# A change to a kernel

A Trainium2 kernel in Tile. Each change is traced through the code before it is run; then its result is given, and at the end why.

## The inputs

From the reference program:

~~~python
kernel_name = 'mk_gnn_resnorm_d2_gnn_r32_04fd47'
~~~

The reference program's inputs, by name, type and shape:

~~~text
x: float32 [3125, 128]
src: int32 [100000]
dst: int32 [100000]
edge_attr_16: float32 [100000, 16]
edge_type_4: int32 [100000]
L0_gnn_W: float32 [128, 128]
L0_gnn_b: float32 [128]
L1_gnn_rel_emb: float32 [4, 8]
L1_gnn_W_l: float32 [4, 128, 512]
L1_gnn_b_l: float32 [4, 512]
L1_gnn_W_r: float32 [4, 128, 512]
L1_gnn_b_r: float32 [4, 512]
L1_gnn_W_e: float32 [4, 24, 512]
L1_gnn_att: float32 [4, 4, 128]
L1_gnn_bias: float32 [4, 128]
L1_gnn_gate: float32 [4]
L1_gnn_g1: float32 [128]
L1_gnn_bt1: float32 [128]
L1_gnn_g2: float32 [128]
L1_gnn_bt2: float32 [128]
L1_gnn_Wf1: float32 [128, 256]
L1_gnn_bf1: float32 [256]
L1_gnn_Wf2: float32 [256, 128]
L1_gnn_bf2: float32 [128]
~~~

## The kernel

This version passes the check below. Parts that the changes do not touch are left out, as marked.

~~~python
from contextlib import ExitStack
import concourse.bass as bass
import concourse.tile as tile
from concourse import mybir
from concourse.bass import ds
from concourse.masks import make_identity
from concourse._compat import with_exitstack
F32 = mybir.dt.float32
I32 = mybir.dt.int32
U16 = mybir.dt.uint16
BF16 = mybir.dt.bfloat16
AF = mybir.ActivationFunctionType
OP = mybir.AluOpType
AX = mybir.AxisListType
ENG = mybir.EngineType
PSUM = bass.MemoryType.PSUM
DRAM = bass.MemoryType.DRAM
P = 128
# ... lines 19 to 21 left out
R = 4
H = 4
HC = H * F
# ... lines 25 to 33 left out
NT = (E + NK * (P - 1)) // P
NTC = -(-NT // P)
PW = 2 + DE
TW = HC + H
BIG = 1.0e30
# ... lines 39 to 43 left out
def general(ctx: ExitStack, tc: tile.TileContext, a, out):
# ... lines 45 to 47 left out
    dram = ctx.enter_context(tc.tile_pool(name="dram", bufs=1, space=DRAM))
# ... lines 49 to 54 left out
        return bass.AP(tensor=src.tensor, offset=src.offset, ap=[[0, parts], [1, n]])
# ... lines 56 to 69 left out
    with tc.tile_pool(name="srt", bufs=1) as srt, tc.tile_pool(name="srt2", bufs=3) as srt2, \
            tc.tile_pool(name="srtp", bufs=1, space=PSUM) as srtp:
# ... lines 72 to 100 left out
        nc.vector.scalar_tensor_tensor(key_b, blk, float(R), typ_i, op0=OP.mult, op1=OP.add)
# ... lines 102 to 196 left out
    edges = ctx.enter_context(tc.tile_pool(name="edges", bufs=1))
    sp = edges.tile([P, NT, PW], F32, name="sp")
    nc.sync.dma_start(sp, sorted_d.rearrange("(p t) w -> p t w", p=P))
    def src_of(t):
        return bass.IndirectOffsetOnAxis(ap=sp[:, t, 0:1].bitcast(I32), axis=0)
    h_all = edges.tile([NB, NBLK, F], F32, name="h_all")
    with tc.tile_pool(name="l0c", bufs=1) as l0c, tc.tile_pool(name="l0", bufs=4) as l0, \
            tc.tile_pool(name="l0p", bufs=4, space=PSUM) as l0p:
# ... lines 205 to 240 left out
    with tc.tile_pool(name="m0c", bufs=1) as m0c, tc.tile_pool(name="m0", bufs=3) as m0, \
            tc.tile_pool(name="m0p", bufs=2, space=PSUM) as m0p:
# ... lines 243 to 248 left out
        for b in range(NBLK):
# ... lines 250 to 255 left out
            lb = nc.values_load(last0_i[0:1, b:b + 1], engines=[ENG.SP], min_val=0, max_val=NT,
# ... lines 257 to 289 left out
    with tc.tile_pool(name="tbc", bufs=1) as tbc, tc.tile_pool(name="tb", bufs=2) as tb, \
            tc.tile_pool(name="tbp", bufs=2, space=PSUM) as tbp:
# ... lines 292 to 301 left out
        with nc.allow_non_contiguous_dma(reason="32 values"):
# ... lines 303 to 322 left out
        for b in range(NBLK):
# ... lines 324 to 327 left out
            row = tb.tile([NB, R, TW], F32, name="row")
# ... lines 329 to 336 left out
    with tc.tile_pool(name="at", bufs=3) as at, tc.tile_pool(name="atp", bufs=1, space=PSUM) as atp:
        T = {}
        accp = at.tile([NB, TW], F32, name="acc1", bufs=4)
# ... lines 340 to 384 left out
        def stage_d(t):
# ... lines 386 to 389 left out
            tm = at.tile([NB, H], F32, name="tm")
# ... lines 391 to 422 left out
            acc = at.tile([NB, TW], F32, name="acc1", bufs=4)
# ... lines 424 to 438 left out
    with tc.tile_pool(name="fc", bufs=1) as fc, tc.tile_pool(name="fw", bufs=1) as fw, \
            tc.tile_pool(name="fp", bufs=2, space=PSUM) as fp:
        def row(name, n, parts=NB):
# ... lines 442 to 468 left out
        with nc.allow_non_contiguous_dma(reason="256 values"):
# ... lines 470 to 558 left out
WA = 32
WQ = 64
TT = 784
TR = 112
TC = TT // TR
GT = 8
NGR = TT // GT
NQ = TT // 4
NP = 3200
NB2 = NP // P
NPW = NP + WQ
XW = HC + H
RW = 4 * P + 2
LO = -1.0e28
class Ordered:
    def __init__(self, tc, engine):
        self.tc, self.engine, self.last = tc, engine, None
    def __getattr__(self, name):
        f = getattr(self.engine, name)
        def issue(*args, **kw):
            ins = f(*args, **kw)
            if self.last is not None:
                self.tc.add_manual_dep(ins.ins, self.last,
                                       mybir.DependencyInfo(mybir.DependencyClass.NoSync, mybir.DependencyReason.DATA),
                                       reason="order of issue")
# ... lines 584 to 586 left out
def behind(b):
    return min(NQ, -(-int(TT * (P * (b + 1) / N) ** 0.5 + 6) // 4))
UD, ND, SHI = 52, 240, NB2
# ... lines 590 to 605 left out
def windows(ctx: ExitStack, tc: tile.TileContext, a, out, flag):
    nc = tc.nc
    cst = ctx.enter_context(tc.tile_pool(name="cst", bufs=1))
    dram = ctx.enter_context(tc.tile_pool(name="fdram", bufs=1, space=DRAM))
    S = {}
    seg_d = S["seg_d"] = dram.tile([TT, P], BF16, name="seg_d")
# ... lines 612 to 617 stand in the diff
    ident = cst.tile([P, P], F32, name="f_ident")
    loc_e = cst.tile([P, TT], BF16, name="loc_e")
    src_e = S["xli_e"] = cst.tile([P, TT], I32, name="src_e")
    typ_e = cst.tile([P, TT], BF16, name="typ_e")
    d0_i = S["d0_i"] = cst.tile([1, TT], I32, name="d0_i")
    tb = S["tb"] = cst.tile([16, 2 * TT + 1], BF16, name="tb")
    tk = S["tk"] = cst.tile([16, 2 * TT], BF16, name="tk")
    ns2 = S["ns2"] = cst.tile([16, 2 * TT], BF16, name="ns2")
    iw = cst.tile([P, P], F32, name="iw")
# ... lines 627 to 634 stand in the diff
    make_identity(nc, ident)
    nc.gpsimd.iota(iw, pattern=[[1, P]], base=0, channel_multiplier=0, allow_small_or_imprecise_dtypes=True)
    nc.gpsimd.iota(pid, pattern=[[0, 1]], base=0, channel_multiplier=1)
    nc.gpsimd.iota(ir, pattern=[[1, R]], base=0, channel_multiplier=0, allow_small_or_imprecise_dtypes=True)
    def bcast(src, n, parts):
        return bass.AP(tensor=src.tensor, offset=src.offset, ap=[[0, parts], [1, n]])
    def of_tile(t, col):
        return bass.IndirectOffsetOnAxis(ap=col[:, t:t + 1], axis=0)
# ... lines 643 to 646 left out
    def onehot8(pool, g, w, ve=nc.vector):
        o = pool.tile([P, GT, w], F32, name="oh")
        ve.tensor_tensor(o, loc_e[:, g * GT:(g + 1) * GT].unsqueeze(2).to_broadcast([P, GT, w]),
                         iw[:, :w].unsqueeze(1).to_broadcast([P, GT, w]), op=OP.is_equal)
        return o
    def ints(pool, name, op, v, op2=None, v2=None):
        t = pool.tile([P, 1], I32, name=name)
        nc.vector.tensor_scalar(t, pid, v, v2, op0=op, op1=op2) if op2 else \
            nc.vector.tensor_scalar(t, pid, v, None, op0=op)
        f = pool.tile([P, 1], F32, name=name + "f")
        nc.vector.tensor_copy(f, t)
# ... lines 658 to 663 stand in the diff
        dc_i = l0c.tile([1, UD], I32, name="dc_i")
        ic = l0c.tile([P, 12 * SHI], BF16, name="ic")
        il = l0c.tile([P, P], BF16, name="il")
        pool = Ordered(tc, nc.gpsimd)
        def gather(t):
            pool.indirect_dma_start(out=xg[:, t % XG, :F], out_offset=None, in_=a["x"], in_offset=of_tile(t, src_e))
        with tc.tile_pool(name="pr", bufs=1) as pr, tc.tile_pool(name="prp", bufs=2, space=PSUM) as prp:
# ... lines 671 to 698 left out
            thr = pr.tile([1, NQ], F32, name="thr")
            nc.vector.memset(thr, 0.0)
            for b in range(NB2):
                if behind(b) < NQ:
# ... lines 703 to 709 left out
            nc.vector.tensor_copy(il, iw)
# ... lines 711 to 726 left out
            for k, t1 in ((2, 4 * UP), (4, 4 * UQ)):
# ... lines 728 to 730 left out
                nc.vector.tensor_tensor(df, v0[:, :, 0:1].to_broadcast([TC, TR // k, k]), v0, op=OP.subtract)
# ... lines 732 to 734 left out
            rfl = pr.tile([16, 3, TT], F32, name="rfl")
            nc.sync.dma_start(rfl.rearrange("p i t -> p (i t)"),
                              bass.AP(tensor=fl_d.tensor, offset=fl_d.offset, ap=[[0, 16], [1, 3 * TT]]))
# ... lines 738 to 742 left out
            nc.vector.tensor_tensor(loc, dst, wt.unsqueeze(2).to_broadcast([TR, TC, P]), op=OP.subtract)
            to_e(loc_e, loc)
            lastt = E // P
            assert E - lastt * P == 32
            nc.vector.memset(loc_e[32:64, lastt:], -1.0)
            nc.vector.memset(loc_e[64:, lastt:], -1.0)
            nc.vector.memset(loc_e[:, lastt + 1:], -1.0)
            nc.vector.tensor_copy(d0_i, rB[0:1])
# ... lines 751 to 758 stand in the diff
            rm = pr.tile([TR, TC, RW], BF16, name="rm")
            b, k, f, l = (rm[:, :, o:o + P] for o in (0, P + 2, 2 * P + 2, 3 * P + 2))
            nc.vector.memset(k[:, :, 0:1], 0.0)
            nc.vector.tensor_tensor(k[:, :, 1:], dst[:, :, 1:], dst[:, :, :P - 1], op=OP.is_equal)
            nc.vector.tensor_scalar(b, k, 1.0, BIG, op0=OP.subtract, op1=OP.mult)
            nc.vector.memset(rm[:, :, P:P + 2], -BIG)
            nsr = pr.tile([TR, TC], F32, name="nsr")
            nc.vector.tensor_tensor(nsr, dst[:, :, 0], dst[:, :, P - 1], op=OP.not_equal)
            nc.vector.tensor_tensor(src, dst, dst[:, :, 0:1].to_broadcast([TR, TC, P]), op=OP.is_equal)
            nc.vector.tensor_tensor(f, src, nsr.unsqueeze(2).to_broadcast([TR, TC, P]), op=OP.mult)
            nc.vector.tensor_tensor(l, dst, dst[:, :, P - 1:].to_broadcast([TR, TC, P]), op=OP.is_equal)
# ... lines 770 to 772 left out
            sj = pr.tile([1, TT], F32, name="sj")
            def count(j, n):
                nc.vector.tensor_reduce(bad[0:1, j:j + 1], sj[:, :n], AX.X, OP.add)
            for j, (w, x, y) in enumerate((
                    (W, rF[0:1], rL[0:1]), (WQ - WW + 1, rF4[:, :, 0], rF4[:, :, 3]),
# ... lines 778 to 786 left out
            nc.vector.tensor_tensor(sj[:, :TT - 1], rF[0:1, 1:], rL[0:1, :TT - 1], op=OP.is_lt)
            count(5, TT - 1)
            nc.vector.tensor_tensor(sj[:, :NGR - 2], rF[0:1, 2 * GT::GT], rL[0:1, GT - 1:TT - 2 * GT:GT], op=OP.is_le)
            count(6, NGR - 2)
            nc.vector.tensor_tensor(sj[:, :NQ], rF4[:, :, 0], thr, op=OP.is_lt)
            count(7, NQ)
# ... lines 793 to 795 left out
            nc.vector.tensor_reduce(bs, bp, AX.X, OP.add)
            nc.vector.tensor_scalar(flag, bs, 0.0, None, op0=OP.is_gt)
            lk = pr.tile([16, TT, 2], F32, name="lk")
            nc.vector.memset(lk[:, 0, 0:1], 0.0)
            nc.vector.tensor_tensor(lk[:, 1:, 0], rF[:, 1:], rL[:, :TT - 1], op=OP.is_equal)
            nc.vector.tensor_tensor(lk[:, :, 1], rF, rL, op=OP.is_equal)
            lkf = lk.rearrange("p t i -> p (t i)")
            nc.vector.tensor_scalar(tb[:, :2 * TT], lkf, 1.0, BIG, op0=OP.subtract, op1=OP.mult)
            nc.vector.memset(tb[:, 2 * TT:], -BIG)
# ... lines 805 to 808 left out
        with tc.tile_pool(name="m0c", bufs=1) as m0c, tc.tile_pool(name="l0", bufs=2) as l0, \
                tc.tile_pool(name="l0e", bufs=1) as l0e, tc.tile_pool(name="m0", bufs=2) as m0, \
                tc.tile_pool(name="l0p", bufs=1, space=PSUM) as l0p, \
                tc.tile_pool(name="m0p", bufs=1, space=PSUM) as m0p:
            pe, ve, act, sp = (Ordered(tc, e) for e in (nc.tensor, nc.vector, nc.scalar, nc.sync))
            jobs = {}
            def at_step(s, eng, f):
                jobs.setdefault((s, eng), []).append(f)
# ... lines 817 to 819 left out
            arow = l0e.tile([R * H, F], F32, name="arow")
# ... lines 821 to 824 left out
            fb = wl.rearrange("p r w -> p (r w)")[:, :TT]
# ... lines 826 to 828 left out
            ones = l0e.tile([P, P], F32, name="fones")
            nc.vector.memset(ones, 1.0)
            p2 = l0e.tile([P, 2], F32, name="p2")
            p1_ = ints(l0e, "p1_", OP.logical_shift_right, 1)
            for i in range(2):
                nc.vector.tensor_scalar(p2[:, i:i + 1], p1_, float(i), None, op0=OP.is_equal)
# ... lines 835 to 840 stand in the diff
                        p0 = r * 2 * DE + i * DE
                        sp.dma_start(we[p0:p0 + DE], a["L1_gnn_W_e"][r, 0:DE, :])
                        sp.dma_start(attr[p0:p0 + DE], bcast(a["L1_gnn_att"][r], HC, DE))
                sp.dma_start(arow, a["L1_gnn_att"].rearrange("r h c -> (r h) c"))
            def load_table_weights():
                sp.dma_start(w0, a["L0_gnn_W"])
                sp.dma_start(b0, bcast(a["L0_gnn_b"], F, P))
                sp.dma_start(wl[:, :, :HC], a["L1_gnn_W_l"].rearrange("r f h -> f r h"))
                sp.dma_start(wr, a["L1_gnn_W_r"].rearrange("r f h -> f r h"))
                with nc.allow_non_contiguous_dma(reason="32 values"):
                    sp.dma_start(cr[0:DR, :], a["L1_gnn_rel_emb"].rearrange("r d -> d r"))
            def edge_weights():
                act.activation(weh, we, AF.Copy)
                ve.tensor_sub(wel, we, weh.bitcast(F32))
                ve.tensor_mul(attr, attr, we)
                v2 = l0e.tile([P, H], F32, name="v2")
                ve.tensor_reduce(v2, attr.rearrange("p (h c) -> p h c", h=H), AX.X, OP.add)
# ... lines 858 to 880 stand in the diff
                n = row.shape[-1]
                hi = m0.tile([1, 2, XW], F32R, name="xh", bufs=3)
                act.activation(hi[:, 0, :n], row, AF.Copy)
                ve.tensor_sub(hi[:, 1, :n], row, hi[:, 0, :n].bitcast(F32))
                for i in range(2):
                    sp.dma_start(cbl[p0 + i:p0 + i + 1, r, :n].bitcast(F32), hi[:, i, :n].bitcast(F32))
            def linear_weights(r):
                def f():
                    at_ = m0.tile([P, HC], F32, name="xf")
                    sp.dma_start(at_, bcast(a["L1_gnn_att"][r], HC, P))
                    row = m0.tile([1, XW], F32, name="xlr", bufs=3)
                    sp.dma_start(row[:, :HC], bcast(a["L1_gnn_b_l"][r], HC, 1))
                    for w in (wl[:, r], row):
# ... lines 894 to 896 left out
                        ve.tensor_reduce(w[:, HC:XW], tmp[:n].rearrange("p (h c) -> p h c", h=H), AX.X, OP.add)
                        ve.tensor_scalar(w[:, HC:XW], w[:, HC:XW], SLOPE, None, op0=OP.mult)
                    halves(r, 0, row)
                return f
            def constant(r):
                def f():
                    cw = m0.tile([P, HC], F32, name="xf")[:DR + 1]
                    sp.dma_start(cw[0:DR], a["L1_gnn_W_e"][r, DE:DE + DR, :])
                    sp.dma_start(cw[DR:DR + 1], bcast(a["L1_gnn_b_r"][r], HC, 1))
                    cp = bank().rearrange("p a b -> p (a b)")[0:1]
                    pe.matmul(cp, cr[:, r:r + 1], cw, start=True, stop=True)
                    halves(r, 2, cp)
                return f
            p5, p31 = ints(l0e, "p5", OP.logical_shift_right, 5), ints(l0e, "p31", OP.bitwise_and, 31)
# ... lines 911 to 917 stand in the diff
                v = a["edge_attr_16"].rearrange("e d -> (e d)")
                w = P * DE
                o = c * TR * w
                full = min(TR, (E * DE - o) // w)
                if full < TR:
                    ve.memset(rows, 0.0)
                sp.dma_start(rows[:full], v[o:o + full * w].rearrange("(p x) -> p x", x=w))
                if full < TR:
                    rest = E * DE - o - full * w
                    sp.dma_start(rows[full:full + 1, :rest],
                                 v[o + full * w:E * DE].rearrange("(q x) -> q x", q=1))
            def turn_chunk(c, k0):
                if k0 == 0:
                    ees[c] = l0.tile([P, TR, 2, DE], F32, name="ee")
# ... lines 932 to 935 left out
                hi = ee[:, :, 0, k0:k0 + 4]
                tv = tp.rearrange("p k t -> p t k")
                act.activation(hi.bitcast(F32R), tv, AF.Copy)
                ve.tensor_sub(ee[:, :, 1, k0:k0 + 4], tv, hi)
# ... lines 940 to 946 stand in the diff
            sp.dma_start(fb, bcast(fl_d[2:3, :], TT, P))
            places()
            load_edge_weights()
            load_table_weights()
            for k0 in range(0, DE, 4):
                turn_chunk(0, k0)
            for c in range(1, TC):
                at_step(step_of(QC * (c - 1) + 3), "sp", lambda c=c: load_chunk(c))
                for k0 in range(0, DE, 4):
                    at_step(step_of(QC * c) - 6 + k0 // 4, "ve", lambda c=c, k0=k0: turn_chunk(c, k0))
            X = {}
            def onehot4(u):
                o = X["oh", u] = l0.tile([P, 4, WA], F32, name="oh", bufs=3)
                ve.tensor_tensor(o, loc_e[:, 4 * u:4 * u + 4].unsqueeze(2).to_broadcast([P, 4, WA]),
                                 iw[:, :WA].unsqueeze(1).to_broadcast([P, 4, WA]), op=OP.is_equal)
            def turned(us):
                mp = bank()
# ... lines 964 to 973 stand in the diff
            def sums0(u):
                o = X.pop(("oh", u))
                sg = l0p.tile([P, F + 1], F32, name="sg")
                for i in range(4):
                    t = 4 * u + i
                    pe.matmul(sg[i * WA:(i + 1) * WA], o[:, i], xg[:, t % XG], start=True, stop=True)
                    if t + XG < TT:
                        gather(t + XG)
                X["sg", u] = sg
            def out_copy(u):
                g = X["sgs", u] = l0.tile([P, F + 1], F32, name="sgs")
                act.activation(g, X.pop(("sg", u)), AF.Copy)
            def spread0(u):
                q = X["ohq", u] = l0.tile([P, WQ], F32, name="ohq")
                ve.tensor_scalar(q, iw[:, :WQ], rv[:, u:u + 1], None, op0=OP.is_equal)
            def out0(u):
                g, q = X.pop(("sgs", u)), X.pop(("ohq", u))
                fo = X["fo", u] = l0p.tile([P, 2, WQ], F32, name="fo")
                pe.matmul(fo[:, 0], g[:, :F], q, start=True, stop=True)
                pe.matmul(fo[:, 1], g[:, F:].to_broadcast([P, P]), q, start=True, stop=True)
            def add0(u):
                n = node(4 * u, ENG.DVE)
                ve.tensor_tensor(acc0[:, :, ds(n, WQ)], acc0[:, :, ds(n, WQ)], X.pop(("fo", u)), op=OP.add)
            A = l0e.tile([P, SHI, ND + 12], F32, name="A")
            lo_f = l0e.tile([P, TD], F32, name="lo_f")
            c_f = l0e.tile([P, TD], F32, name="c_f")
            tmp_i = l0e.tile([P, TD], I32, name="tmp_i")
# ... lines 1001 to 1010 left out
            def count(u):
                w = counted(u)
                cn = l0p.tile([P, SHI, w], F32, name="dn")
                for i in range(4):
                    t = 4 * u + i
                    ol = l0.tile([P, P], BF16, name="ol", bufs=4)
                    ve.tensor_scalar(ol, il, lo_f[:, t:t + 1], None, op0=OP.is_equal)
                    oc = l0.tile([P, SHI * w], BF16, name="oc", bufs=4)
                    ve.tensor_scalar(oc, ic[:, :SHI * w], c_f[:, t:t + 1], None, op0=OP.is_equal)
                    pe.matmul(cn.rearrange("p a b -> p (a b)"), ol, oc, start=(i == 0), stop=(i == 3))
                X["cn", u] = cn
            def count_add(u):
                n = nc.values_load(dc_i[0:1, u:u + 1], engines=[ENG.DVE], min_val=0, max_val=ND - 1,
                                   skip_runtime_bounds_check_because="a node's number, bounded")
                v = A[:, :, ds(n, counted(u))]
                ve.tensor_tensor(v, v, X.pop(("cn", u)), op=OP.add)
# ... lines 1027 to 1033 left out
            def counted_sums(k):
                if k == 0:
                    X["dn"] = l0p.tile([P, 2, ND], F32, name="dn")
                pe.matmul(X["dn"][:, 0], X.pop(("xc", k)), A[:, k, :ND], start=(k == 0), stop=False,
                          skip_group_check=True)
                if k == SHI - 2:
                    X["as"] = l0e.tile([P, ND], F32, name="as")
# ... lines 1041 to 1057 left out
            def block(b, s):
# ... lines 1059 to 1066 left out
                def mean():
                    mw = m0p.tile([P, F + 1], F32, name="mw")
# ... lines 1069 to 1093 left out
                    htp = m0p.tile([P, F], F32, name="mw")
                    pe.transpose(htp, d["y0"], ident)
                    act.activation(new("ht", [P, F], 2), htp, AF.Copy)
                def tables():
                    xa = m0p.tile([P, R, H], F32, name="mw")
                    pe.matmul(xa, two[:, 0], cbl[:, :, HC:], start=True, stop=False)
                    pe.matmul(xa, d["ht"], wl[:, :, HC:], start=False, stop=True)
                    for r in range(R):
                        xp, xq = (m0p.tile([P, HC], F32, name="xp", bufs=3) for _ in range(2))
# ... lines 1103 to 1105 left out
                        xl = d["xl", r] = m0.tile([P, XW], F32, name="xlr", bufs=3)
                        xh = d["xh", r] = m0.tile([P, 2, HC], F32R, name="xh", bufs=3)
                        act.activation(xh[:, 0], xq, AF.Copy)
                        act.activation(xl[:, :HC], xp, AF.Copy)
                        act.activation(xl[:, HC:], xa[:, r], AF.Copy)
                        d["xq", r] = xq
                def half(r):
                    xh = d["xh", r]
                    sp.dma_start(xl_v[b][:, r], d["xl", r])
                    ve.tensor_sub(xh[:, 1], d["xq", r], xh[:, 0].bitcast(F32))
                    sp.dma_start(xr_v[b][:, r], xh.bitcast(F32).rearrange("p s w -> p (s w)"))
                at_step(s, "ve", take)
                at_step(s + 1, "ve", mean)
                at_step(s + 2, "act", lambda: act.activation(d["ng"], d["ng"], AF.Exp))
                at_step(s + 3, "ve", stats)
                at_step(s + 4, "act", lambda: act.activation(d["mv"][:, 1:2], d["mv"][:, 1:2], AF.Sqrt))
                at_step(s + 5, "ve", scaled)
                at_step(s + 6, "ve", turn)
                at_step(s + 7, "burst", tables)
                for r in range(R):
                    at_step(s + 8, "half", lambda r=r: half(r))
            for b in range(NB2):
                block(b, max(behind(b) - UD, C2 + 4 * b if b * P < ND else 0) + 1)
            at_step(NS, "ve", rows_of_sources)
            for f in range(NQ // 4):
                at_step(turned_at(f), "edges", range(4 * f, 4 * f + 4))
            last = max(s for s, _ in jobs)
            onehot4(UD)
            for s in range(last + 1):
                u = UD + s
                for f in jobs.pop((s, "sp"), []):
                    f()
                if UD < u <= NQ:
                    out_copy(u - 1)
                edges = jobs.pop((s, "edges"), [])
                for us in edges:
                    turned(us)
                halves_ = jobs.pop((s, "half"), [])
                if halves_:
                    halves_.pop(0)()
                if u + 1 < NQ:
                    onehot4(u + 1)
                if halves_:
                    halves_.pop(0)()
                if u < NQ:
                    spread0(u)
                for f in halves_:
# ... lines 1153 to 1158 stand in the diff
                    if i == 0 and UD < u <= NQ:
                        add0(u - 1)
# ... lines 1161 to 1166 stand in the diff
                if u < NQ:
                    sums0(u)
                for f in jobs.pop((s, "burst"), []):
                    f()
                for us in edges:
                    keep(us)
    acc1 = ctx.enter_context(tc.tile_pool(name="ac1", bufs=1)).tile([P, NPW], F32, name="acc1")
    nc.vector.memset(acc1, 0.0)
    with tc.tile_pool(name="ac", bufs=1) as ac, tc.tile_pool(name="at", bufs=2) as at, \
            tc.tile_pool(name="atp", bufs=1, space=PSUM) as atp:
# ... lines 1177 to 1188 left out
        nc.vector.scalar_tensor_tensor(pqh, pq, float(H), ph, op0=OP.mult, op1=OP.add)
        def sel(name, n, f):
            t = ac.tile([P, n], F32, name=name)
            nc.vector.tensor_scalar(t, iw[:, :n], f, None, op0=OP.is_equal)
            return t
        hrsel, qm, rsum, rsel = sel("hrsel", 16, p16), sel("qm", GT, pq), sel("rsum", 32, pqh), sel("rsel", R, p4)
        tps = atp.tile([16, P], F32, name="row", bufs=2)
# ... lines 1196 to 1201 left out
        nc.vector.tensor_reduce(gs[:, 0:1], gw, AX.X, OP.max)
        nc.vector.tensor_scalar(gw, gw, gs[:, 0:1], None, op0=OP.subtract)
        nc.scalar.activation(gw, gw, AF.Exp)
        nc.vector.tensor_reduce(gs[:, 1:2], gw, AX.X, OP.add)
# ... lines 1206 to 1210 left out
        nc.vector.tensor_reduce(gwr, gj, AX.X, OP.add)
        nc.vector.tensor_scalar(gwr, gwr, 1.0 / H, None, op0=OP.mult)
        RG, EG = 3, 2 * GT
        m2 = ac.tile([16, (RG + 1) * EG], F32, name="m2")
        d2 = ac.tile([16, (RG + 1) * EG], F32, name="d2")
        tb, tk, ns2 = S["tb"], S["tk"], S["ns2"]
        mc = at.tile([16, 1], F32, name="mc", bufs=3)
        nc.vector.memset(mc, -BIG)
# ... lines 1219 to 1238 stand in the diff
                rv_ = S["rm_d"][u * 4:u * 4 + 8, :]
                for i in range(4):
                    sp.dma_start(g["rm"][i * 32:(i + 1) * 32],
                                 bass.AP(tensor=rv_.tensor, offset=rv_.offset + i * RW,
                                         ap=[[4 * RW, 2], [0, 16], [1, RW]]))
            d["w"] = []
            for i, k in windows_of(u):
# ... lines 1246 to 1248 left out
                sp.dma_start(w[:n * 2 * R].bitcast(F32), xr_n[ds(n4, n)].rearrange("n k c -> (n k) c"))
                d["w"].append((w, slice(i * P, (i + k) * P), n * 2 * R))
        def load(u):
            d = Q[u]
            d["xl"] = at.tile([P, 4, XW], F32, name="xl", bufs=10)
            for i in range(4):
                pool.indirect_dma_start(out=d["xl"][:, i], out_offset=None, in_=xl_d,
                                        in_offset=of_tile(u * 4 + i, S["xli_e"]))
        def onehots(u):
            d = Q[u]
            d["oh"] = at.tile([P, 512], F32R, name="oht", bufs=2)
            ve.tensor_scalar(d["oh"], d["sg"], p64, None, op0=OP.is_equal)
        def distance(u):
            d = Q[u]
            d["far"] = at.tile([P, 512], BF16, name="far", bufs=1)
            act.activation(d["far"], d["sg"], AF.Abs, bias=pm)
        def masked(u):
            d = Q[u]
            d["ea"] = at.tile([P, 512], F32R, name="ea", bufs=2)
            ve.scalar_tensor_tensor(d["ea"], d["far"], 16.0, d["er"], op0=OP.is_lt, op1=OP.mult)
        def linear(u):
            d, g = Q[u], G[u // 2]
# ... lines 1271 to 1278 stand in the diff
            pe.matmul(z, weh[:, hs[h]], d["ea"], start=True, stop=False)
            pe.matmul(z, wel[:, hs[h]], d["ea"], start=False, stop=False)
            for w, c, n in d["w"]:
                pe.matmul(z[:, c], w[:n, hs[h]], d["oh"][:n, c], start=False, stop=False)
            for i in range(4):
                pe.matmul(z[:, es[i]], d["xl"][:, i, hs[h]], ident, is_transpose=True,
                                 start=False, stop=(i == 3))
            d["z", h] = z
        def relu(u, h):
            d = Q[u]
            d["r", h] = at.tile([P, 512], F32, name="relu", bufs=5)
# ... lines 1290 to 1305 stand in the diff
                             start=False, stop=True, skip_group_check=True)
        def masks(d):
            return d["rm"][:, 0:P], d["rm"][:, 1:P + 1], d["rm"][:, P + 2:2 * P + 2]
        def local1(g):
            d = G[g]
            b, bn, k = masks(d)
            m = at.tile([P, P], F32, name="m", bufs=1)
            ve.tensor_tensor_scan(m, b, d["row"], -BIG, op0=OP.add, op1=OP.max)
            d["y"] = at.tile([P, P], F32, name="y", bufs=1)
            ve.tensor_tensor_scan(d["y"][:, ::-1], bn[:, ::-1], m[:, ::-1], -BIG, op0=OP.add, op1=OP.max)
            d["e"] = at.tile([P, P], F32, name="e", bufs=1)
            ve.scalar_tensor_tensor(d["e"], d["y"], LO, d["row"], op0=OP.max, op1=OP.subtract)
            d["v"] = at.tile([P, 4], F32, name="v")
            ve.tensor_scalar_max(d["v"][:, 0:2], d["y"][:, 0:P:P - 1], LO)
        def local_exp(g):
            d = G[g]
            d["p"] = at.tile([P, P], F32, name="p", bufs=1)
            act.activation(d["p"], d["e"], AF.Exp, scale=-1.0)
        def local2(g):
            d = G[g]
# ... lines 1326 to 1333 left out
            ve.tensor_tensor(d["x"], v.unsqueeze(1).to_broadcast([P, GT, 4]),
                             qm.unsqueeze(2).to_broadcast([P, GT, 4]), op=OP.mult)
        def alphas(g):
            d = G[g]
# ... lines 1338 to 1342 left out
        def ends_p(g):
            d = G[g]
            d["xp"] = atp.tile([16, GT, 4], F32, name="sm_p")
            pe.matmul(d["xp"], hrsel, d["x"], start=True, stop=True)
        def ends(g):
            xp = G[g]["xp"]
# ... lines 1349 to 1354 left out
        def joint(g):
            c0, n = g * 2 * GT, min(WJ, 2 * TT - g * 2 * GT)
            k0 = g % RG * EG
            return n, slice(k0, k0 + n), tb[:, c0:c0 + n], tb[:, c0 + 1:c0 + n + 1], tk[:, c0:c0 + n]
        def joined1(g):
            d = G[g]
# ... lines 1361 to 1371 left out
        def joined2(g):
            d = G[g]
# ... lines 1374 to 1393 left out
        def joined3_p(g):
            d = G[g]
            d["rp"] = atp.tile([P, GT, 2], F32, name="sm_p")
            pe.matmul(d["rp"], hrT, d["rho"], start=True, stop=True)
        def joined3(g):
            d = G[g]
            rp = d["rp"]
            rq = at.tile([P, GT, 2], F32, name="rq")
            ve.tensor_tensor(rq, rp, qm.unsqueeze(2).to_broadcast([P, GT, 2]), op=OP.mult)
            r2 = at.tile([P, 2], F32, name="r2")
            ve.tensor_reduce(r2, rq.rearrange("p q i -> p i q"), AX.X, OP.add)
# ... lines 1405 to 1408 left out
        def joined4_p(g):
            d = G[g]
            d["wp"] = atp.tile([P, GT, H], F32, name="sm_p")
            pe.matmul(d["wp"], d["f"], rsum, start=True, stop=True)
        def joined4(g):
            d = G[g]
            wp = d["wp"]
            oh = onehot8(at, g, WA, ve)
            d["wo"] = at.tile([P, GT, H, WA], F32, name="wo")
            ve.tensor_tensor(d["wo"], wp.unsqueeze(3).to_broadcast([P, GT, H, WA]),
                                    oh.unsqueeze(2).to_broadcast([P, GT, H, WA]), op=OP.mult)
        def sums(u):
            d, g = Q[u], G[u // 2]
            ag = atp.tile([P, F], F32, name="ag")
            for h in range(H):
                for i in range(4):
                    pe.matmul(ag[cg[i], :], g["wo"][:, (u % 2) * 4 + i, h], d["xl"][:, i, hs[h]],
                                     start=(h == 0), stop=(h == H - 1))
# ... lines 1427 to 1446 stand in the diff
                f(i // every)
        LATE = 8
        def zr(u, h):
# ... lines 1450 to 1457 stand in the diff
            part(joined4, s, 8, 2, NGR)
            part(alphas, s, 4, 2, NGR)
            part(onehots, s, 0, 1, NQ)
            zr(u, 0)
            zr(u, 1)
            for h in (2, 3):
                if 0 <= u - 1 < NQ:
                    score(u - 1, h)
            part(score_end, s, 3, 2, NGR)
            part(ends_p, s, 4, 2, NGR)
            part(joined3_p, s, 7, 2, NGR)
            part(ends, s, 4, 2, NGR)
            part(joined1, s, 6, 2, NGR)
            part(local1, s, 3, 2, NGR)
            part(joined3, s, 7, 2, NGR)
            part(masked, s, 0, 1, NQ)
            part(spread, s, LATE, 1, NQ)
            part(sums, s, LATE, 1, NQ)
            zr(u, 2)
            part(joined_exp, s, 6, 2, NGR)
            part(local_exp, s, 3, 2, NGR)
            part(sums_out, s, LATE, 1, NQ)
            zr(u, 3)
            part(joined2, s, 6, 2, NGR)
            part(local2, s, 3, 2, NGR)
            part(linear, s, 1, 1, NQ)
            part(add_sums_p, s, LATE, 1, NQ)
# ... lines 1485 to 1491 stand in the diff
            tc.tile_pool(name="fp", bufs=2, space=PSUM) as fp:
        def row(name, n):
            t = fc.tile([P, n], F32, name="f_" + name)
            nc.scalar.dma_start(t, bcast(a["L1_gnn_" + name], n, P))
# ... lines 1496 to 1498 left out
        gw = row("gate", R)
        gm = fc.tile([P, 2], F32, name="fgm")
        nc.vector.tensor_reduce(gm[:, 0:1], gw, AX.X, OP.max)
        nc.vector.tensor_scalar(gw, gw, gm[:, 0:1], None, op0=OP.subtract)
        nc.scalar.activation(gw, gw, AF.Exp)
        nc.vector.tensor_reduce(gm[:, 1:2], gw, AX.X, OP.add)
        nc.vector.reciprocal(gm[:, 1:2], gm[:, 1:2])
        nc.vector.tensor_scalar(gw, gw, gm[:, 1:2], None, op0=OP.mult)
        bias = row("bias", R * F)
# ... lines 1508 to 1512 left out
        g1, bt1, g2, bt2, bf2 = (row(x, F) for x in ("g1", "bt1", "g2", "bt2", "bf2"))
# ... lines 1514 to 1518 left out
        with nc.allow_non_contiguous_dma(reason="256 values"):
# ... lines 1520 to 1532 left out
        for b in range(NB2):
            tp = fp.tile([P, F], F32, name="hm")
            nc.tensor.transpose(tp, acc1[:, b * P:(b + 1) * P], ident)
# ... lines 1536 to 1541 left out
        for b in range(NB2):
            x = r1[:, b]
            nc.vector.tensor_scalar(x, x, mv1[:, b, 0:1], rs1[:, b:b + 1], op0=OP.subtract, op1=OP.mult)
# ... lines 1545 to 1601 left out
~~~

## The check

Each version is built for the chip and then run in the instruction-level simulator with its race detector on. The run must end, and the outputs must be finite and agree with the reference within bounds. A version can fail by a data race, a semaphore race, a deadlock, NaN or inf, wrong values, a read of memory that it has not written, or a refusal by the build. The simulator fills memory that was never written with NaN and refuses most reads of bytes that still belong to an earlier tile. Tile gives a tile its slot at its first write; tiles of one tag take their slots in the order in which the code first writes them, while other ready work may be reordered; a deadlock over slots is found when the kernel is built. The race detector takes semaphore waits and drains, with what follows from them, as order. Queue order serves between TensorE's matmuls and transposes, except in the row-tile case below; on another engine it does not order a compute instruction's write after an earlier compute instruction's read, whatever the distance. It also counts as data races, when nothing orders them, two engines on one PSUM bank and 32-partition quadrant, reads included; two matmuls from different row tiles of one tiling mode into one bank and quadrant; and two Pool instructions in which different Q7 cores both read or both write the same 16 partitions, the cores being counted from each operand's start partition. A wait on an engine's compute instruction covers its earlier compute instructions. Most reads of SBUF or PSUM bytes last written under another tensor's name are refused, padding included.

## Change 1, to the kernel above

~~~diff
--- before.py
+++ after.py
@@ -612,6 +612,8 @@
     rm_d = S["rm_d"] = dram.tile([TT, RW], BF16, name="rm_d")
     fl_d = dram.tile([3, TT], F32, name="fl_d")
     eat_d = dram.tile([NQ, 2 * DE, 512], F32, name="eat_d")
+    lb_d = dram.tile([NQ // 4, P, 16 * H * R], F32, name="lb_d")
+    v2_d = dram.tile([P, H], F32, name="v2_d")
     xl_d = dram.tile([NP * R, XW], F32, name="xl_d")
     xr_d = dram.tile([NP * R * 2, HC], F32, name="xr_d")
     h_d = dram.tile([NB2, P, F], F32, name="fh_d")
@@ -627,8 +629,6 @@
     pid = cst.tile([P, 1], I32, name="pid")
     ir = cst.tile([P, R], F32, name="ir")
     attw = cst.tile([P, H, 2, WA], F32, name="attw")
-    vw = cst.tile([P, 2, WA], F32, name="vw")
-    tm = tng = cst.tile([P, TT, R], BF16, name="tmr")
     rv = cst.tile([P, NQ], F32, name="rv")
     weh = cst.tile([P, HC], F32R, name="weh")
     wel = cst.tile([P, HC], F32R, name="wel")
@@ -658,6 +658,7 @@
         return f
     with tc.tile_pool(name="l0c", bufs=1) as l0c:
         acc0 = l0c.tile([P, 2, NPW], F32, name="acc0")
+        tng = l0c.tile([P, TT, R], BF16, name="tng")
         XG, TD = 24, 4 * UD
         xg = l0c.tile([P, XG, F + 1], F32, name="xg")
         nc.vector.memset(xg[:, :, F:], 1.0)
@@ -751,8 +752,9 @@
             nc.vector.tensor_scalar_min(dc_i, rF4[:, :UD, 0], float(ND - 1))
             typ = floats("typ", typi)
             to_e(typ_e, typ)
-            nc.vector.tensor_tensor(tm, typ_e.unsqueeze(2).to_broadcast([P, TT, R]),
+            nc.vector.tensor_tensor(tng, typ_e.unsqueeze(2).to_broadcast([P, TT, R]),
                                     ir.unsqueeze(1).to_broadcast([P, TT, R]), op=OP.is_equal)
+            nc.vector.tensor_scalar(tng, tng, 1.0, BIG, op0=OP.subtract, op1=OP.mult)
             seg = pr.tile([TR, TC, P], BF16, name="seg")
             nc.vector.scalar_tensor_tensor(seg, typ, 32.0, loc, op0=OP.mult, op1=OP.add)
             nc.sync.dma_start(seg_d.rearrange("(c p) e -> p c e", p=TR), seg)
@@ -835,6 +837,8 @@
                 nc.vector.tensor_scalar(two[:, i], ones, p2[:, i:i + 1], None, op0=OP.mult)
             cr = l0e.tile([DR + 1, R], F32, name="cr")
             nc.vector.memset(cr, 1.0)
+            vt = l0e.tile([P, 4, H, R], F32, name="vt")
+            i4 = l0e.tile([P, 4], F32, name="i4")
             def load_edge_weights():
                 for i in range(2):
                     for r in range(R):
@@ -858,23 +862,25 @@
                 ve.tensor_scalar(v2, v2, SLOPE, None, op0=OP.mult)
                 atp_ = bank()[:, 0, :R * H]
                 pe.transpose(atp_, arow, ident[:R * H, :R * H])
+                sp.dma_start(v2_d, v2)
+                vd = l0e.tile([P, R, H], F32, name="vd")
+                with nc.allow_non_contiguous_dma(reason="2048 values"):
+                    for t in range(4):
+                        sp.dma_start(vd[32 * t:32 * t + 32], v2_d.rearrange("(r x) h -> x r h", r=R))
+                for t in range(4):
+                    ve.tensor_scalar(vt[:, t].rearrange("p h r -> p r h"), vd, i4[:, t:t + 1], None, op0=OP.mult)
                 ve.memset(attw, 0.0)
-                ve.memset(vw, 0.0)
                 for i in range(2):
-                    ve.tensor_copy(vw[:, i, 16 * i:16 * i + 16].rearrange("p (h r) -> p h r", r=R),
-                                   v2.unsqueeze(2).to_broadcast([P, H, R]))
                     for h in range(H):
                         ve.tensor_scalar(attw[:, h, i, 16 * i + 4 * h:16 * i + 4 * h + 4],
                                          atp_.rearrange("p (r h) -> p h r", r=R)[:, h], 1.0 - SLOPE, None, op0=OP.mult)
             def places():
                 fbv = fb.rearrange("p (u i) -> p u i", i=4)
-                i4 = l0e.tile([P, 4], F32, name="i4")
                 ve.tensor_scalar(i4, iw[:, :4], p5, None, op0=OP.is_equal)
                 ve.tensor_scalar(rv, fbv[:, :, 0], -1.0, p31, op0=OP.mult, op1=OP.add)
                 for i in range(4):
                     ve.scalar_tensor_tensor(rv, fbv[:, :, i], i4[:, i:i + 1], rv, op0=OP.mult, op1=OP.add)
             def rows_of_sources():
-                ve.tensor_scalar(tng, tm, 1.0, BIG, op0=OP.subtract, op1=OP.mult)
                 ve.tensor_scalar_min(typ_e, typ_e, float(R - 1))
                 ve.scalar_tensor_tensor(src_e, src_e, R, typ_e, op0=OP.mult, op1=OP.add)
             def halves(r, p0, row):
@@ -911,7 +917,7 @@
             for i, f in enumerate([edge_weights] +
                                   [linear_weights(r) for r in range(R)] +
                                   [constant(r) for r in range(R)]):
-                at_step(3 + i, "ve", f)
+                at_step(1 + i, "ve", f)
             ees, erows = {}, {}
             def load_chunk(c):
                 rows = erows[c] = l0e.tile([TR, P * DE], F32, name="earow")
@@ -940,7 +946,7 @@
             QC = TR // 4
             NS = NQ - UD
             def turned_at(f):
-                return f * (NS - 6) // (NQ // 4)
+                return 5 + f * (NS - 10) // (NQ // 4)
             def step_of(u):
                 return turned_at(u // 4)
             load_chunk(0)
@@ -964,10 +970,21 @@
                 for j, u in enumerate(us):
                     c, i0 = u // QC, u * 4 % TR
                     pe.transpose(mp[:, j], ees[c][:, i0:i0 + 4].rearrange("p t s d -> p (t s d)"), ident)
-                em = l0.tile([P, 4, P], F32R, name="emt", bufs=3)
+                em = l0.tile([P, 4, P], F32R, name="emt", bufs=2)
                 act.activation(em, mp, AF.Copy)
                 X["emt", us[0]] = em
+            def lin(us):
+                em = X["emt", us[0]].bitcast(F32)
+                ln = X["ln"] = m0p.tile([P, 4, 4, H * R], F32, name="mw")
+                for j in range(4):
+                    pe.matmul(ln[:, j], em[:, j], vt, start=True, stop=True)
+            def lin_add(us):
+                lb = X["lb"] = l0.tile([P, 16, H, R], F32, name="lb")
+                t = 4 * us[0]
+                ve.tensor_tensor(lb, X.pop("ln").rearrange("p j t (h r) -> p (j t) h r", r=R),
+                                 tng[:, t:t + 16].unsqueeze(2).to_broadcast([P, 16, H, R]), op=OP.add)
             def keep(us):
+                sp.dma_start(lb_d[us[0] // 4], X.pop("lb").rearrange("p t h r -> p (t h r)"))
                 em = X.pop(("emt", us[0])).bitcast(F32)
                 for j, u in enumerate(us):
                     sp.dma_start(eat_d[u].rearrange("x (t e) -> t x e", t=4), em[:, j])
@@ -1153,6 +1170,8 @@
                     f()
                 if UD < u <= NQ:
                     out0(u - 1)
+                for us in edges:
+                    lin(us)
                 counts = jobs.pop((s, "count"), [])
                 for i, v in enumerate(counts):
                     count(v)
@@ -1161,6 +1180,8 @@
                     count_add(v)
                 if UD < u <= NQ and not counts:
                     add0(u - 1)
+                for us in edges:
+                    lin_add(us)
                 for e in ("act", "ve"):
                     for f in jobs.pop((s, e), []):
                         f()
@@ -1219,20 +1240,25 @@
         dc = at.tile([16, 1], F32, name="dc", bufs=3)
         nc.vector.memset(dc, 0.0)
         carry = {"m": mc, "d": dc}
-        Q, G = {}, {}
+        Q, G, LB = {}, {}, {}
         pe, ve, act, pool, sp = (Ordered(tc, e) for e in (nc.tensor, nc.vector, nc.scalar, nc.gpsimd, nc.sync))
         es = [slice(i * P, (i + 1) * P) for i in range(4)]
         cg = [slice(i * WA, (i + 1) * WA) for i in range(4)]
         hs = [slice(h * F, (h + 1) * F) for h in range(H)]
+        def load_codes(u):
+            d = Q[u] = {}
+            d["sg"] = at.tile([P, 512], BF16, name="sg", bufs=4)
+            sv = S["seg_d"][u * 4:u * 4 + 4, :]
+            sp.dma_start(d["sg"], bass.AP(tensor=sv.tensor, offset=sv.offset, ap=[[0, P], [1, 512]]))
+            if u % 4 == 0:
+                LB[u // 4] = at.tile([P, 4, 4, H, R], F32, name="lb")
+                sp.dma_start(LB[u // 4].rearrange("p j t h r -> p (j t h r)"), lb_d[u // 4])
         def load_rows(u):
-            d = Q[u] = {}
+            d = Q[u]
             d["er"] = at.tile([P, 512], F32, name="er", bufs=2)
             ev = eat_d[u]
             sp.dma_start(d["er"], bass.AP(tensor=ev.tensor, offset=ev.offset,
                                           ap=[[0, R], [512, 2 * DE], [1, 512]]))
-            d["sg"] = at.tile([P, 512], BF16, name="sg", bufs=3)
-            sv = S["seg_d"][u * 4:u * 4 + 4, :]
-            sp.dma_start(d["sg"], bass.AP(tensor=sv.tensor, offset=sv.offset, ap=[[0, P], [1, 512]]))
             if u % 2 == 0:
                 g = G[u // 2] = {}
                 g["rm"] = at.tile([P, RW], BF16, name="rm", bufs=5)
@@ -1271,8 +1297,7 @@
             if u % 2 == 0:
                 g["lx"] = at.tile([P, 4, 2, H, R], F32, name="lx")
             ve.tensor_tensor(g["lx"][:, :, u % 2],
-                             tng[:, u * 4:u * 4 + 4].unsqueeze(2).to_broadcast([P, 4, H, R]),
-                             d["xl"][:, :, HC:].unsqueeze(3).to_broadcast([P, 4, H, R]), op=OP.add)
+                             LB[u // 4][:, u % 4], d["xl"][:, :, HC:].unsqueeze(3).to_broadcast([P, 4, H, R]), op=OP.add)
         def z_of(u, h):
             d = Q[u]
             z = atp.tile([P, 512], F32, name="z", bufs=3)
@@ -1290,16 +1315,12 @@
             act.activation(d["r", h], d["z", h], AF.Relu)
         def score(u, h):
             d, g = Q[u], G[u // 2]
+            first = u % 2 == 0 and h == 0
+            if first:
+                g["row"] = atp.tile([P, P], F32, name="row", bufs=2)
             for i in range(4):
                 pe.matmul(g["row"][cg[i], :], attw[:, h, u % 2], d["r", h][:, es[i]],
-                                 start=False, stop=False, skip_group_check=True)
-        def score_edges(u):
-            d, g = Q[u], G[u // 2]
-            if u % 2 == 0:
-                g["row"] = atp.tile([P, P], F32, name="row", bufs=2)
-            for i in range(4):
-                pe.matmul(g["row"][cg[i], :], vw[:, u % 2], d["ea"].bitcast(F32)[:, es[i]],
-                                 start=(u % 2 == 0), stop=False, skip_group_check=True)
+                                 start=first, stop=False, skip_group_check=True)
         def score_end(g):
             d = G[g]
             pe.matmul(d["row"], d["lx"].rearrange("p i u h r -> p (i u h r)"), ident, is_transpose=True,
@@ -1427,20 +1448,20 @@
             d["ag"] = ag
         def spread(u):
             d = Q[u]
-            d["ohq"] = at.tile([P, P], F32, name="ohq")
-            ve.tensor_scalar(d["ohq"], iw, rv[:, u:u + 1], None, op0=OP.is_equal)
+            d["ohq"] = at.tile([P, WQ], F32, name="ohq")
+            ve.tensor_scalar(d["ohq"], iw[:, :WQ], rv[:, u:u + 1], None, op0=OP.is_equal)
         def sums_out(u):
             d = Q[u]
             d["ags"] = at.tile([P, F], F32, name="ags")
             act.activation(d["ags"], d["ag"], AF.Copy)
         def add_sums_p(u):
             d = Q[u]
-            d["fo"] = atp.tile([P, P], F32, name="fo")
+            d["fo"] = atp.tile([P, WQ], F32, name="fo")
             pe.matmul(d["fo"], d["ags"], d["ohq"], start=True, stop=True)
         def add_sums(u):
             fo = Q.pop(u)["fo"]
             n = node(u * 4, ENG.DVE)
-            ve.tensor_tensor(acc1[:, ds(n, WQ)], acc1[:, ds(n, WQ)], fo[:, :WQ], op=OP.add)
+            ve.tensor_tensor(acc1[:, ds(n, WQ)], acc1[:, ds(n, WQ)], fo, op=OP.add)
         def part(f, s, lag, every, n):
             i = s - lag
             if i >= 0 and i % every == 0 and i // every < n:
@@ -1450,8 +1471,9 @@
             if 0 <= u < NQ:
                 z_of(u, h)
                 relu(u, h)
-        for s in range(-1, NQ + LATE + 2):
+        for s in range(-2, NQ + LATE + 2):
             u = s - 1
+            part(load_codes, s, -2, 1, NQ)
             part(load_rows, s, -1, 1, NQ)
             part(load, s, 0, 1, NQ)
             part(distance, s, 0, 1, NQ)
@@ -1485,7 +1507,6 @@
             part(add_sums, s, LATE, 1, NQ)
             part(joined4_p, s, 7, 2, NGR)
             if 0 <= u < NQ:
-                score_edges(u)
                 score(u, 0)
                 score(u, 1)
     with tc.tile_pool(name="fc", bufs=1) as fc, tc.tile_pool(name="fw", bufs=3) as fw, \
~~~

### Trace

1. Hunks, in order.
   - New DRAM tiles `lb_d` [49,128,256] and `v2_d` [128,4].
   - `vw` leaves `cst`. `tm`/`tng` becomes one `tng` in `l0c`, with both of its steps done in the `pr` block.
   - `vt` and `i4` are allocated in `l0e` before the helper functions.
   - `edge_weights` sends `v2` through `v2_d` to `vd`, then to `vt`.
   - `rows_of_sources` loses the `tng` line.
   - Weight jobs start at step 1, and `turned_at` changes.
   - `emt` goes to 2 bufs. New `lin` (PSUM tag `mw`), `lin_add` (tag `lb`), and a DMA in `keep`.
   - Second phase: `load_codes`, `LB`, `sg` bufs=4, and `linear` reads `LB`.
   - `score_edges` is removed and `score` starts `row`. `ohq` and `fo` shrink to 64 columns. The loop starts at -2.

2. Who writes `tng` before `lin_add`? `tensor_tensor(tng, ...)` and `tensor_scalar(tng, tng, 1.0, BIG...)` write all of [P,TT,R] from `typ_e`. `typ_e` is filled by `to_e` just before and is changed only at step NS=196-52=144. The values are 0 or -1e30 in bf16, as before. In the second phase the printed `linear` no longer names `tng`, so closing `l0c` strands no printed reader. Hidden lines may name `tm`, and cannot be checked.

3. Is `vt` indexed correctly? `v2` partition p0 = r*32+i*16+d. The view `"(r x) h -> x r h"` gives x = i*16+d, so vd[32t+x, r, h] = v2[r*32+x, h]. The product with `i4[:, t:t+1]` (p>>5 == t) leaves vt[p,t,h,r] nonzero only for p in block t. In `turned`, each transpose turns `"p t s d -> p (t s d)"`, so partition t*32+s*16+d of `em[:, j]` holds the hi or lo part of edge tile t. Contracting over 128 partitions gives out[edge, t, h*4+r] = sum over x of e*v2. The blocks agree.

4. Order and writers for `vt`. `i4` is written in `places()`, called before the step loop, and the name is now bound earlier in the enclosing scope. `p5` is set before that call. `v2` is written by VectorE. The DMA to `v2_d`, the four DMAs to `vd` and then `tensor_scalar` are all on pool tiles, so each read-after-write carries a wait. Two DMAs on one queue are unordered by the queue alone, as the Trainium skill's DMA page states; here the dependency on the tile `v2_d` supplies the completion wait. Can VectorE, waiting for `vd`, block SP? SP's next item needs only `v2`, already issued on VectorE, and no earlier SP item waits for `vd`. No cycle forms.

5. Steps. turned_at(f) = 5 + f*134//49, giving f=0: 5, f=1: 7, f=7: 24, f=48: 136. All are distinct and below 144. `edge_weights` is at step 1, so `vt` comes before the first `lin` at step 5. Chunk 1: load at step_of(31-28)=5, turned at 24-6=18 to 21, first use at 24. Chunk 2: load at 24, after the last reader of `earow` at 21. Chunk 6: turned_at(42)=119, turned at 113 to 116, used at 119. `ee` with 2 slots: chunk c-2's last transposes precede chunk c's turning. The short chunk is zeroed by `ve.memset(rows, 0.0)`, so padding edges yield 0 rather than NaN.

6. The `lin` matmul. Output `ln[:, j]` has 4*16=64 columns and the moving `vt` 4*4*4=64. The ranks differ, as they do in `pe.matmul(d["wp"], d["f"], rsum)` with [P,8,4] against 32 columns. `ln` is 256 fp32 = 1 KiB, inside one bank. Each j uses `start=True` on disjoint columns and nothing accumulates later, so clearing the bank's bits loses nothing. Both operands are fp32 in SBUF. `lin_add` on VectorE has one PSUM input, `ln`, and one SBUF input, both starting at partition 0.

7. Could `mw`, with one slot, deadlock? In an edges step PE runs the transposes, `out0`, then `lin`; VectorE then runs `lin_add`, before the "ve" jobs and the burst that write `mw` again. `htp` is read inside `turn`, and `xa` is read by activations inside `tables`. Could the `mw` of `mean` stay live past its step? Those lines are left out. However, blocks scheduled by `C2 + 4 * b` lie 4 apart, so one block's `turn` (s+6) falls at the next block's s'+2, between its `mean` and `stats`. Holding `mw` from s'+1 to s'+3 would already block that `turn`. So it is most likely free by the end of `mean`.

8. Does `lin` interact with `xp` (3 slots)? `tables` at s+7 leaves `xq` for the `half` jobs at s+8. PE may stall in the burst until VectorE reaches the first `half`. That comes before `lin_add` in VectorE's order, and before it VectorE meets only the previous step's finished work. The wait runs forward. `keep`'s new DMA, issued before the `half` DMAs, needs `lb`, already issued on VectorE before the burst.

9. Slots for `emt` and `lb`: `emt` is written in `turned`, read by `lin`, and kept by DMA in the same step. Edges steps are at least 2 apart, so 2 bufs suffice. Space: `emt` gives back 2048 B and `lb` takes 2*1024 B. `vt` adds 256 B, `vd` 64 B, and `vw` gives back 256 B. Growth is 64 B per partition; the total cannot be formed from the printed lines. The second phase drops 6272+256+512 B and adds 2048+1024 B.

10. `load_codes`: lag -2 gives s=-2: u=0, s=-1: u=1, s=0: u=2. `Q[u]` is made one step before `load_rows(u)`. `sg` is read at s=u by `distance` and `onehots`; live tiles u, u+1, u+2 fit 4 slots. LB[k] is loaded at s=4k-2 and last read by linear(4k+3) at s=4k+4. LB[k+2] is written at 4k+6, so 2 slots hold. LB[48] is loaded at s=190 from lb_d[48], written at step 136. At s=-2, u=-3 is rejected by every guard shown.

11. Layout: `lb` is (t h r) with t=4j+i, and LB is "p j t h r". `LB[u//4][:, u % 4]` is [P,4,H,R], matching `lx[:, :, u % 2]`. The old term was v2 of the edge's own type in every r; the new one is type r's v2 in column r. They differ only where -1e30 is added, so the scores agree.

12. Is `row` started correctly without `score_edges`? score(u,0) for even u starts four matmuls, each writing a whole 32-partition quadrant through 32 `attw` columns. The skill's PSUM page says a start clears the bank only in the quadrants written, so cg[1] does not clear cg[0]. Then h=1..3 and odd u add, and `score_end` adds the transpose. All 128 columns are covered by `es[i]`, each `es[i]` going to its own quadrant's columns 0-127. The group is complete.

13. `ohq` and `fo` at 64 columns: `add_sums` used only `fo[:, :WQ]` before, so the dropped columns had no reader.

14. Weighing: no fault is found. The riskiest new access is `ln` in the single `mw` slot; `lin_add`, issued before the "ve" and "burst" users of that tag, closes it as far as the print shows. What remains is the hidden body of `mean`, hidden names, and 64 B of space. The forecast is a pass.

Verdict before the run: it passes the check (chance of passing: 82 in 100).

### Result

The version passed the check. It also gave the right result on a Trainium2 chip.

## Why change 1 passed

A near version read memory that it had not written, or went out of bounds:

~~~text
RuntimeError: Attempt to read data for sbuf tensor vt_397 (id: 63) accessed memory that's uninitialized
~~~

From that version to this one:

~~~diff
--- before.py
+++ after.py
@@ -918,5 +918,5 @@
                                   [linear_weights(r) for r in range(R)] +
                                   [constant(r) for r in range(R)]):
-                at_step(3 + i, "ve", f)
+                at_step(1 + i, "ve", f)
             ees, erows = {}, {}
             def load_chunk(c):
@@ -947,5 +947,5 @@
             NS = NQ - UD
             def turned_at(f):
-                return f * (NS - 6) // (NQ // 4)
+                return 5 + f * (NS - 10) // (NQ // 4)
             def step_of(u):
                 return turned_at(u // 4)
~~~

The weakest place is the first read of `vt`. `pe.matmul(ln[:, j], em[:, j], vt, ...)` runs in every edges step, while `vt` is written only inside `edge_weights`, a "ve" job. The passing version queues that job with `at_step(1 + i, "ve", f)`, so at step 1, and `return 5 + f * (NS - 10) // (NQ // 4)` puts the first edges step at 5. In program order the four `tensor_scalar` writes therefore precede `lin`, and Tile adds the wait for them.

In the near version `edge_weights` sat at step 3, and `f * (NS - 6) // (NQ // 4)` gives 0 for f=0 and 2 for f=1 (138//49), so `lin` in two edges steps, 0 and 2, reads `vt` before any write has been traced. The message says so: `vt_397` "accessed memory that's uninitialized". Tile waits only for a write that comes earlier in the code.

In the kernel before the change the early steps were harmless. No `lin` existed, and `vw` and `attw` were read only in the second phase. The rule on unwritten memory comes from the check and the message. That the near version would read stale bytes on a chip is likely, not run.

The trace in hindsight. Step 5 decided it: "`edge_weights` is at step 1, so `vt` comes before the first `lin` at step 5". Its numbers recount correctly: 5, 7, 24, 119 and 136, with chunk 1 turned at 18 to 21. Step 4 followed the writers of `vt`. Step 14 named `ln` in the one `mw` slot as the riskiest access, whereas the near run broke on `vt`, which steps 4 and 5 had already closed. Step 7 rested on the left-out body of `mean`, step 2 on left-out lines that might name `tm`, and step 9 on a space total that could not be formed. The pass settles all three: the build found no deadlock over slots, no missing name and no lack of space.

To carry over. When a new consumer joins steps of a hand-scheduled job table, compute the first step that reads each new tile and the step whose job writes it; Tile orders a read only after writes that the code issues earlier.
